# A change to a kernel

A Trainium2 kernel in raw Bass. Each change is traced through the code before it is run; then its result is given, and at the end why.

## The inputs

From the reference program:

~~~python
kernel_name = 'mk_gnn_resnorm_d2_gnn_r8_4d85a6'
~~~

The reference program's inputs, by name, type and shape:

~~~text
x: float32 [6250, 128]
src: int32 [200000]
dst: int32 [200000]
L0_gnn_W: float32 [128, 128]
L0_gnn_att: float32 [1, 4, 64]
L1_gnn_linA_w: float32 [3, 128, 256]
L1_gnn_linA_b: float32 [3, 128]
L1_gnn_linB_w: float32 [3, 1, 128]
L1_gnn_linB_b: float32 [3, 1]
L1_gnn_lin_w: float32 [3, 128, 256]
L1_gnn_lin_b: float32 [3, 128]
L1_gnn_gamma: float32 [2, 128]
L1_gnn_beta: float32 [2, 128]
L1_gnn_final_w: float32 [128, 128]
L1_gnn_final_b: float32 [128]
~~~

## The kernel

This version passes the check below. Parts that the changes do not touch are left out, as marked.

~~~python
from contextlib import ExitStack, contextmanager
import numpy as np
import concourse.bass as bass
from concourse import mybir
F32 = mybir.dt.float32
I32 = mybir.dt.int32
BF16 = mybir.dt.bfloat16
ALU = mybir.AluOpType
ACT = mybir.ActivationFunctionType
P = 128
T = 4
GE = P * T
W = 32
S = 3
# ... lines 15 to 24 left out
C_ID, C_A2, C_A1, C_LH, C_LP, C_B, C_AB = (P * n for n in range(7))
C_BB, C_LB, C_GA, C_BE = (P * 7 + n for n in range(4))
PW = P * 7 + 4
# ... lines 28 to 34 stand in the diff
PREP_MORE = PREP_WA + 4
def reached(k0, off, n, done=None):
    if done is not None and not done["ahead"]:
        return False
    return not isinstance(k0, int) or k0 + off >= n
def node_steps(eng, turns, order, per=BU):
    def step(turn, off, new=True):
# ... lines 42 to 45 left out
        for off in range(per):
            step(turn, off)
    with eng.Fori(2, turns) as turn:
        for off in range(per):
            step(turn, off)
    for off in range(max(lag for lag, stage in order)):
        step(turns, off, new=False)
class Window:
    def __init__(self, g, node, n, w, q, k):
        self.g, self.node, self.n, self.w, self.q, self.k = g, node, n, w, q, k
def gnn_kernel(nc, x, src, dst, W0, att, linA_w, linA_b, linB_w, linB_b, lin_w, lin_b, gamma, beta, final_w, final_b,
               out):
    N, D = x.shape
    E = src.shape[0]
    L = linA_w.shape[0]
    assert D == P and N % (NB * BU) == 0 and N % (CH * BU) == 0
    CQ = 4
    QP = -(-E // (GE * CQ))
    NG = QP * CQ
    assert NG % U == 0 and QP <= P and L * 4 * D + D <= U * T * 2 * D - N // NB * D
    QW = GE * CQ
    QF = E // QW
# ... lines 68 to 71 left out
    AC = max(NA, N // NB * TW // 2)
    C = D // H
    NW = 1 + 2 * H + 7 + 3 * L - 2
# ... lines 75 to 85 stand in the diff
        def sb(name, shape, dt=F32):
            return ctx.enter_context(nc.sbuf_tensor(name, shape, dt))
        def sem(name):
            return ctx.enter_context(nc.semaphore(name))
        PS = [ctx.enter_context(nc.psum_tensor(f"ps{n}", [P, 512], F32)) for n in range(8)]
        xT = sb("xT", [P, N])
        mh = sb("mh", [P, NA])
        acc = sb("acc", [P, 2, AC])
        hT = mh[:, 0:N]
        dstI = acc[0:QP, 0, 0:QW].bitcast(I32)
        srcI = acc[0:QP, 0, QW:2 * QW].bitcast(I32)
# ... lines 97 to 102 stand in the diff
        per_group = sb("per_group", [P, NG], I32)
        base_sb = per_group[0:1, :]
# ... lines 105 to 110 left out
        baseF = sb("baseF", [P, CQ])
        baseI = sb("baseI", [P, CQ], I32)
        moreF = sb("moreF", [P, CQ])
        moreI = sb("moreI", [P, 2, CQ], I32)
# ... lines 115 to 121 stand in the diff
        selw = sb("selw", [P, 4, T * W])
        selT16 = selT.bitcast(BF16)[:, :, 0:GE]
        awin = sb("awin", [S * W, 4, D], BF16)
        junk = sb("junk", [P, GE])
        weighted = sb("weighted", [P, 4, T * D])
        R = weighted[:, 0:2, :]
        ex = weighted[:, 2:4, :]
        mx = sb("mx", [P, 4, 2])
        sm = sb("sm", [P, 4, S, 2])
        sm16 = sb("sm16", [P, 4, S - 1, 2], BF16)
        rhs16 = sb("rhs16", [P, 2, S, 2 * H], BF16)
        dg = sb("dg", [P, 2, S, W], BF16)
# ... lines 134 to 136 left out
        mnew = sb("mnew", [P, 2, W])
        dd = sb("dd", [P, 4, 2 * W])
# ... lines 139 to 145 stand in the diff
        tbl = room(0, TW)
        xblk = room(BU * TW, D)
        atile = room(BL * TW, D)
        hblk = room(BL * TW + BU * D, NB)
        rows_all = acc[:, :, :].rearrange("p s n -> p (s n)")
        a3_all = acc[:, :, :].bitcast(BF16).rearrange("p s n -> p (s n)")
        si_all = weighted[:, :, :].rearrange("p a b -> p (a b)")[:, 0:NT * BU * H]
        yblk = atile[:, :, 0:NB]
        gblk = ring[:, 5:8, :].rearrange("p a b -> p (a b)")[:,
# ... lines 155 to 167 left out
        cur = sb("cur", [P, PW])
# ... lines 169 to 180 left out
        ident16 = sb("ident16", [P, P], BF16)
        iotaR = sb("iotaR", [P, W, S])
        selr = ring[:, 0:4, :].bitcast(BF16)[:, :, 0:T * W * S].rearrange("p b (t m) -> p b t m", t=T)
# ... lines 184 to 198 left out
        zeros16 = sb("zeros16", [W, S * D], BF16)
# ... lines 200 to 203 left out
        prep = sem("prep")
        weightsT_ps = sem("weightsT_ps")
        weightsT_kept = sem("weightsT_kept")
# ... lines 207 to 212 stand in the diff
        more_loaded = sem("more_loaded")
        more_copied = sem("more_copied")
# ... lines 215 to 230 left out
        gat_sems = {name: sem(f"gat_{name}") for name in (
                    "selT sel pen sjT mx dg mxs ma hi r1 mid r2 e8s den den4 rhs e8 mnew dd mkept ex "
                    "ee R nd tt acc").split()}
        gat_sems["al"] = [sem(f"gat_al{n}") for n in range(4)]
        mp_sems = {name: sem(f"mp_{name}") for name in (
                    "selT sel rep hk hidden part logit gate selw agg acc").split()}
        gat = dict(ahead=True, rows=lambda k, off: (gathered[off % U], 8 * k + 64 * (off // U + 1)),
                              window=lambda k, off: (win_in[off % 4], 8 * k + 32 * (off // 4 + 1)), **gat_sems)
        mp = dict(ahead=True, rows=lambda k, off: (gathered[off % U], 8 * k + (8 * NG + 64 * (off // U + 1))),
# ... lines 240 to 280 left out
        l_stats = sem("l_stats")
        l_bn = sem("l_bn")
# ... lines 283 to 288 stand in the diff
        f_st = sem("f_st")
        f_mv = sem("f_mv")
# ... lines 291 to 295 left out
        def nodes(turn, off, per=BU):
            return bass.ds(turn * (per * NB) + off * NB, NB)
# ... lines 298 to 301 left out
        def row(turn, off, width, lo, n=D):
            return bass.ds(turn * (BL * width) + (off * width + lo), n)
        def chunk(turn, off):
            return bass.ds(turn * (BU * CH) + off * CH, CH)
        block = ctx.enter_context(nc.Block())
        def windows_before(eng, q):
            eng.wait_ge(x_total, L + 1)
            return eng.value_load(windows[0:1, bass.ds(q, 1)], min_val=0, max_val=MAXW)
# ... lines 310 to 327 left out
        def _(sp):
            sp.wait_ge(pads_filled, 2)
            for tile, lst in ((dstI, dst), (srcI, src)):
                sp.dma_start(tile[0:QF, :], lst[0:QF * QW].rearrange("(q e) -> q e", e=QW)).then_inc(edges_loaded, 16)
                sp.dma_start(tile[QF:QF + 1, 0:E - QF * QW],
                             lst[QF * QW:E].rearrange("(q e) -> q e", q=1)).then_inc(edges_loaded, 16)
            def col(ap):
                return ap.rearrange("(p o) -> p o", o=1)
            with nc.allow_non_contiguous_dma(reason="columns of small weights"):
# ... lines 337 to 345 left out
                sp.dma_start(params[:, :, C_B:C_B + D],
# ... lines 347 to 352 left out
                        sp.dma_start(params[:, l, C_GA:C_GA + 1], col(gamma[l, :])).then_inc(weights_loaded, 16)
                        sp.dma_start(params[:, l, C_BE:C_BE + 1], col(beta[l, :])).then_inc(weights_loaded, 16)
# ... lines 355 to 360 stand in the diff
            sp.dma_start(SI[N * H:NA * H, :].rearrange("(n h) o -> n (h o)", h=H),
                         zeros[:, :]).then_inc(pads_stored, 16)
            with sp.Fori(0, NT) as it:
                for u in range(BU):
                    sp.wait_ge(tbl_made, it * (3 * BU) + (3 * u + 3))
                    sp.dma_start(T0[bass.ds(it * (NB * BU) + u * NB, NB), :],
                                 tbl[0:NB, u, 0:TW]).then_inc(tbl_out[u], 16)
                sp.dma_start(SI[bass.ds(it * (NB * BU * H), NB * BU * H), :]
                             .rearrange("(b n h) o -> n b (h o)", h=H, n=NB),
                             si_all[0:NB, bass.ds(it * (BU * H), BU * H)]
                             .rearrange("n (b h) -> n b h", h=H)).then_inc(si_out, 16)
            sp.wait_ge(prep, PREP_MORE)
            sp.dma_start(MORE.rearrange("o (q c) -> (o q) c", c=CQ), moreI[0:QP, 1, :]).then_inc(more_stored, 16)
            sp.wait_ge(more_stored, 16)
# ... lines 375 to 387 stand in the diff
                gat_window(0, off)
            with sp.Fori(1, NG // U) as turn:
                k0 = turn * U
                for off in range(U):
                    gat_window(k0, off)
# ... lines 393 to 399 stand in the diff
                n, u = turn * BL, off % BU
                if reached(n, off, BU):
# ... lines 402 to 404 left out
            sp.wait_ge(gat["acc"], NG)
            node_steps(sp, NT // 2, ((0, load_x),), BL)
            with sp.Fori(0, L) as l:
                kl = l * NG
                km = kl + windows_before(sp, l)
                with sp.Fori(0, NT // 2) as it:
                    for half in range(2):
                        sp.wait_ge(l_rows, l * (NT * BU) + it * BL + (half * BU + BU))
                        sp.wait_ge(l_hrows, l * (NT * BU) + it * BL + (half * BU + BU))
                        sp.dma_start(T1[bass.ds(it * (NB * BL) + half * NB * BU, NB * BU), :]
# ... lines 415 to 417 left out
                with sp.Fori(0, NT // 2) as it:
                    for half in range(2):
                        sp.wait_ge(l_alo, l * (NT * BU) + it * BL + (half * BU + BU))
                        sp.dma_start(A3[bass.ds(it * (NB * BL) + half * NB * BU, NB * BU), :]
                                     .rearrange("(b n) c -> n b c", n=NB),
                                     a3_all[0:NB, row(it, half * BU, S * D, 0, BU * S * D)]
                                     .rearrange("n (b c) -> n b c", c=S * D)).then_inc(a_out[half], 16)
# ... lines 425 to 427 left out
                def window(k0, off):
                    base = sp.value_load(base_sb[0:1, bass.ds(k0 + off, 1)], min_val=0, max_val=N - 1)
                    if reached(k0, off, 4):
                        sp.wait_ge(mp["hk"], km + k0 + (off - 3))
                    sp.dma_start(awin[:, off % 4, :],
                                 A3[bass.ds(base, W), :].rearrange("n (s d) -> (n s) d",
                                     s=S)).then_inc(win_in[off % 4], 16)
# ... lines 435 to 438 left out
                    for off in range(U):
                        window(k0, off)
# ... lines 441 to 447 stand in the diff
            with sp.Fori(0, NT) as it:
                for u in range(BU):
                    sp.wait_ge(f_out, it * BU + (u + 1))
                    sp.dma_start(out[bass.ds(it * (NB * BU) + u * NB, NB), :],
# ... lines 452 to 455 left out
        def _(pool):
            pool.iota(iotaI, pattern=[[1, IW]], base=0, channel_multiplier=0).then_inc(iotas_made, 1)
# ... lines 458 to 463 stand in the diff
                u = off % U
                if freed is not None:
# ... lines 466 to 468 left out
                for t in range(T):
                    pool.indirect_dma_start(
                        out=G[:, u, width * t:width * (t + 1)], out_offset=None, in_=table,
                        in_offset=bass.IndirectOffsetOnAxis(ap=idx[:, T * u + t:T * u + t + 1], axis=0),
                    ).then_inc(gathered[u], 16)
            def gather_extra(table, at):
                pool.wait_ge(x_idx, at.w + 1)
                pool.sem_inc(waited, 1)
                for t in range(T):
                    pool.indirect_dma_start(
                        out=G[:, 0, TW * t:TW * (t + 1)], out_offset=None, in_=table,
                        in_offset=bass.IndirectOffsetOnAxis(ap=xidx[:, t:t + 1], axis=0)).then_inc(x_rows, 16)
# ... lines 481 to 497 left out
            with pool.Fori(0, L) as l:
                kl = l * NG
                km = kl + windows_before(pool, l)
# ... lines 501 to 511 left out
        def _(act):
# ... lines 513 to 515 left out
            for l in range(L):
                act.wait_ge(weightsT_ps, l + 2)
                nc.scalar.copy(params[:, l, C_A2:C_A2 + 4 * D], PS[1 + l][:, :]).then_inc(weightsT_kept, 1)
            def table_xT(turn, off):
# ... lines 520 to 524 left out
                nc.scalar.copy(hblk[:, u, :], PS[u][:, 0:NB]).then_inc(xT_blk, 1)
            def table_save(turn, off):
                act.wait_ge(xT_blk, turn * BU + (off + 1))
                nc.scalar.copy(xT[:, nodes(turn, off)], hblk[:, off % BU, :]).then_inc(xT_saved, 1)
            node_steps(act, NT, ((1, table_xT), (2, table_save)))
            def copy_idx(k0, off):
                nc.scalar.copy(idx[:, T * (off % U):T * (off % U) + T],
                               idx_all[:, bass.ds(k0 * T + off * T, T)]).then_inc(idx_ready, 1)
            act.wait_ge(prep, PREP_IDX)
            for off in range(LOOKAHEAD):
                copy_idx(0, off)
            def gat_pen(k0, off, done=gat):
                if reached(k0, off, 2, done):
                    act.wait_ge(done["mx"], k0 + (off - 1))
                act.wait_ge(done["selT"], k0 + (off + 1))
                nc.scalar.activation(pen[:, off % 2, :], selT16[:, off % 4, :], ACT.Identity, bias=negbig[:, 0:1],
                                     scale=BIG).then_inc(done["pen"], 1)
            def gat_den4(k0, off, done=gat):
# ... lines 543 to 545 left out
                nc.scalar.copy(den4[:, off % 2, :], PS[6 + off % 2][0:H, 0:W]).then_inc(done["den4"], 1)
# ... lines 547 to 576 left out
            def copy_idx_extra(at):
                act.wait_ge(x_free, at.w + (at.q + 1))
                nc.scalar.copy(xidx[:, :], idx_all[:, bass.ds(at.g * T, T)]).then_inc(x_idx, 1)
# ... lines 580 to 583 left out
            def ln_block(turn, off):
# ... lines 585 to 587 left out
                nc.scalar.copy(gblk[:, off % BU, :, :], acc[:, :, nodes(turn, off, BL)]).then_inc(ln_blk, 1)
# ... lines 589 to 595 left out
            def ln_to_x1(turn, off):
                act.wait_ge(ln_x1T, turn * BL + (off + 1))
                nc.scalar.copy(xT[:, nodes(turn, off, BL)], PS[spare(off)][:, 0:NB]).then_inc(ln_x1, 1)
            def ln_to_h(turn, off):
                nc.scalar.copy(hT[:, nodes(turn, off, BL)], PS[spare(off)][:, 0:NB]).then_inc(ln_h, 1)
            act.wait_ge(gat["acc"], NG)
            node_steps(act, NT // 2, ((0, ln_block), (7, ln_sqrt), (10, ln_to_x1), (10, ln_to_h)), BL)
            with act.Fori(0, L) as l:
                kl = l * NG
                km = kl + windows_before(act, l)
# ... lines 606 to 608 left out
                def keep(turn, off):
                    act.wait_ge(l_blk, turn * BL + lb + (off + 1))
                    nc.scalar.copy(hT[:, nodes(turn, off, BL)], hblk[:, off % BU, :]).then_inc(l_kept, 1)
                def h_rows(turn, off):
                    n, u = turn * BL + lb, off % BU
                    act.wait_ge(l_tab_ps, n + (off + 1))
                    nc.scalar.copy(rows_all[0:NB, row(turn, off, TW, 0)], PS[u][0:NB, 0:D]).then_inc(l_hrows, 1)
# ... lines 616 to 621 left out
                def a_high(turn, off):
                    act.wait_ge(l_a_ps, turn * BL + lb + (off + 1))
                    nc.scalar.copy(a3_all[0:NB, row(turn, off, S * D, 0)], PS[off % BU][0:NB, 0:D]).then_inc(l_ahi, 1)
                def a_middle(turn, off):
                    act.wait_ge(l_arem, turn * BL + lb + (off + 1))
                    nc.scalar.copy(a3_all[0:NB, row(turn, off, S * D, D)], atile[0:NB, off % BU, :]).then_inc(l_amid, 1)
# ... lines 628 to 630 left out
                node_steps(act, NT // 2, ((2, a_high), (4, a_middle)), BL)
                def mp_selT(k0, off, done=mp):
                    if reached(k0, off, 4, done):
                        act.wait_ge(done["hk"], km + k0 + (off - 3))
                    act.wait_ge(done["rep"], kl + k0 + (off + 1))
                    nc.scalar.copy(selT16[0:S * W, off % 4, :], PS[4 + off % 2][0:S * W, :]).then_inc(done["selT"], 1)
                def gate_of(k0, off, done=mp):
                    act.wait_ge(done["logit"], km + k0 + (off + 1))
                    nc.scalar.activation(gate[:, off % 4, :], logit[:, off % 4, :], ACT.Sigmoid,
                                         bias=cur[:, C_BB:C_BB + 1]).then_inc(done["gate"], 1)
                def step(k0, off, new=True):
                    if new:
                        mp_selT(k0, off)
                    if reached(k0, off, U - LOOKAHEAD) and new:
# ... lines 645 to 657 left out
                def relu(turn, off):
                    act.wait_ge(l_emb_ps, turn * BU + l * (CT * BU) + (off + 1))
                    nc.scalar.activation(hT[:, chunk(turn, off)], PS[off % BU][:, 0:CH], ACT.Relu,
                                         bias=cur[:, C_LB:C_LB + 1]).then_inc(l_emb, 1)
# ... lines 662 to 680 left out
        def _(dve):
# ... lines 682 to 685 left out
            def then(ins):
                done[0] += 1
                ins.then_inc(prep, 1)
                dve.wait_ge(prep, done[0])
# ... lines 690 to 699 left out
            then(v.tensor_scalar(ident[:, :], iotaF[:, 0:P], pF[:, 0:1], None, ALU.is_equal))
            assert done[0] == PREP_IDENT
            then(v.tensor_copy(ident16[:, :], ident[:, :]))
            then(v.tensor_copy(iotaR[:, :, :], iotaF[:, 0:W].unsqueeze(2).to_broadcast([P, W, S])))
            then(v.tensor_scalar(headrep[:, :], blkF, pF[:, 2:3], None, ALU.is_equal))
            then(v.tensor_scalar(rep4[:, :], blkF[0:H, :], pF[0:H, 0:1], None, ALU.is_equal))
            then(v.tensor_scalar(dh[:, :], iotaF[:, 0:H], pF[:, 2:3], None, ALU.is_equal))
            then(v.tensor_scalar(dn[:, :], iotaF[:, 0:W], pF[:, 1:2], None, ALU.is_equal))
            then(v.tensor_scalar(dhc[:, :], iotaF[:, 0:H], pF[:, 3:4], None, ALU.is_equal))
            then(v.tensor_scalar(dsel[:, :], iotaF[:, 0:H], float(C), pF[:, 0:1], ALU.mult, ALU.is_equal))
# ... lines 710 to 716 left out
            assert done[0] == PREP_CONST
            dve.wait_ge(edges_loaded, 64)
            then(v.tensor_copy(dstF, dstI))
            dst_g = dstF.rearrange("q (c e) -> q c e", c=CQ)
            then(v.tensor_reduce(moreF[0:QP, :], dst_g, mybir.AxisListType.X, ALU.min))
            then(v.tensor_single_scalar(baseF[0:QP, :], moreF[0:QP, :], float(N - 1), ALU.min))
            then(v.tensor_copy(baseI[0:QP, :], baseF[0:QP, :]))
# ... lines 724 to 729 stand in the diff
                for t in range(T):
                    dve.wait_ge(edgesT_ps, n * T + t + 1)
                    then(v.tensor_copy(dest[:, 0:NG * T].rearrange("p (q c t) -> p t c q", c=CQ, t=T)[:, t, :, :],
                                       PS[4 + t][:, :].rearrange("p (c q) -> p c q", c=CQ)[:, :, 0:QP]))
            then(v.tensor_copy(idx_all[:, NG * T:(NG + LOOKAHEAD) * T], idx_all[:, 0:LOOKAHEAD * T]))
            assert done[0] == PREP_IDX
            dve.wait_ge(weights_loaded, 16 * NW)
            then(v.tensor_scalar(ablk[:, 0:H], dhc[:, :], acol[:, 0:1], None, ALU.mult))
            then(v.tensor_scalar(ablk[:, H:2 * H], dhc[:, :], acol[:, 1:2], None, ALU.mult))
# ... lines 739 to 741 left out
            assert done[0] == PREP_WT
# ... lines 743 to 746 left out
            assert done[0] == PREP_WA
            then(v.scalar_tensor_tensor(dstF, relF, float(N), relF, ALU.is_lt, ALU.mult))
            then(v.tensor_reduce(moreF[0:QP, :], dst_g, mybir.AxisListType.X, ALU.max))
            then(v.tensor_copy(moreI[0:QP, 0, :], moreF[0:QP, :]))
            then(v.tensor_single_scalar(moreI[0:QP, 1, :], moreI[0:QP, 0, :], 5, ALU.arith_shift_right))
            assert done[0] == PREP_MORE
            def table_x(turn, off):
# ... lines 754 to 756 left out
                v.tensor_single_scalar(xblk[0:NB, u, :].unsqueeze(1), xall[0:NB, bass.ds(n + off, 1), :], 0.0,
                                       ALU.add).then_inc(x_blk, 1)
            def table_rows(turn, off):
# ... lines 760 to 764 left out
                v.tensor_single_scalar(tbl[0:NB, u, D:2 * D].rearrange("n (w h) -> n w h", h=H),
                                       PS[u][0:NB, P + D:P + D + H].unsqueeze(1).to_broadcast([NB, W, H]), 0.0,
                                       ALU.add).then_inc(tbl_made, 1)
                v.tensor_single_scalar(si_all[0:NB, bass.ds(n * H + off * H, H)], PS[u][0:NB,
# ... lines 769 to 778 left out
            for q in range(L + 1):
                v.tensor_single_scalar(windows[0:1, q:q + 1], shift[32:33, :], float(q), ALU.mult).then_inc(x_total, 1)
            base, held = {}, {}
            base_regs = [dve.alloc_register(f"base{n}") for n in range(2 * U)]
            def load_bases(k0, lo, hi):
                regs = base_regs[0:hi - lo]
                dve.load(regs, base_sb[0:1, bass.ds(k0 + lo, hi - lo)])
                for n, reg in enumerate(regs):
                    base[lo + n] = dve.snap(reg, min_val=0, max_val=N - 1)
            iotaW = iotaF[:, 0:W].unsqueeze(1).to_broadcast([P, T, W])
            def make_sel(k0, off, made):
                rel4 = rel_all[:, bass.ds(k0 * T + off * T, T)].unsqueeze(2).to_broadcast([P, T, W])
# ... lines 791 to 799 stand in the diff
                    dve.wait_ge(done["pen"], k0 + (off - 3))
                dve.wait_ge(*done["window"](k0, off))
                make_selT(k0, off, selT16, P, pF[:, 1:2], done["selT"])
            def gat_sel(k0, off, done=gat):
                if reached(k0, off, U, done):
                    dve.wait_ge(done["nd"], k0 + (off - U + 1))
                make_sel(k0, off, done["sel"])
# ... lines 807 to 821 left out
            def gat_ma(k0, off, done=gat):
                m = mx[:, off % 4, :]
                dve.wait_ge(done["mxs"], k0 + (off + 1))
                v.scalar_tensor_tensor(sm[:, off % 4, 0, 1:2], m[:, 1:2], SLOPE, m[:, 1:2], ALU.mult,
# ... lines 826 to 840 left out
            def gat_rhs(k0, off, done=gat):
# ... lines 842 to 845 left out
                v.tensor_tensor(rhs16[:, off % 2, :, :].rearrange("p s (a h) -> p s a h", h=H),
                                dh[:, :].unsqueeze(1).unsqueeze(1).to_broadcast([P, S, 2, H]),
                                m.unsqueeze(3).to_broadcast([P, S, 2, H]), ALU.mult).then_inc(done["rhs"], 1)
                v.tensor_tensor(dg[:, off % 2, :, :], dn[:, :].unsqueeze(1).to_broadcast([P, S, W]),
                                m[:, :, 1:2].to_broadcast([P, S, W]), ALU.mult).then_inc(done["dg"], 1)
# ... lines 851 to 897 left out
            def gat_R(k0, off, done=gat):
# ... lines 899 to 901 left out
                v.tensor_tensor(R[:, off % 2, :].rearrange("p (t c) -> p t c", t=T), Grows[:, off % U, :, 0:D],
                                ex[:, off % 2, :].rearrange("p (t c) -> p t c", t=T), ALU.mult).then_inc(done["R"], 1)
            def gat_tt(k0, off, done=gat):
# ... lines 905 to 910 left out
                if reached(k0, off, 1, done):
                    dve.wait_ge(done["acc"], k0 + off)
                v.tensor_tensor(t2[:, 1, :, :], nd, e[:, 1:2, :].to_broadcast([P, 2, W]),
                    ALU.mult).then_inc(done["tt"], 1)
                v.tensor_tensor(t2[:, 0, :, :], held["run"], e[:, 0:1, :].to_broadcast([P, 2, W]),
                                ALU.mult).then_inc(done["tt"], 1)
            def gat_acc(k0, off, done=gat):
                t2 = tt[:, off % 2, :, :].rearrange("p a (s n) -> p a s n", s=2)
                dve.wait_ge(done["tt"], 2 * k0 + (2 * off + 2))
                v.tensor_tensor(held["run"], t2[:, 0, :, :], t2[:, 1, :, :], ALU.add).then_inc(done["acc"], 1)
# ... lines 921 to 942 left out
            def make_extra_sel(at, tile, rows, node, selT_done, sel_done, window):
                v.tensor_single_scalar(shift[:, :], iotaF[:, bass.ds(at.k + 1, 1)], float(W),
                    ALU.mult).then_inc(x_shift, 1)
                dve.wait_ge(x_shift, at.w + 1)
                v.tensor_scalar(xrel[:, :], rel_all[:, bass.ds(at.g * T, T)], shift[:, 0:1], None,
# ... lines 948 to 954 stand in the diff
                                xrel[:, :].unsqueeze(2).to_broadcast([P, T, W]), ALU.is_equal).then_inc(sel_done, 1)
            dve.wait_ge(gat["acc"], NG)
# ... lines 957 to 975 left out
            with extra_windows(dve, 0) as at:
                now, k0 = one_by_one(gat_sems, at.w), NG + at.n
                dve.wait_ge(x_free, at.w + (at.q + 1))
                base[0] = at.node
                make_extra_sel(at, selT16, P, pF[:, 1:2], now["selT"], now["sel"], now["window"](0, 0))
# ... lines 981 to 984 left out
                dve.wait_ge(now["acc"], k0 + 1)
# ... lines 986 to 999 left out
            def ln_divide(turn, off):
# ... lines 1001 to 1004 left out
                v.tensor_tensor(grows[0:NB, u, :].rearrange("n (h c) -> n h c", h=H),
                                PS[u][0:NB, 0:D].rearrange("n (h c) -> n h c", h=H),
                                dens[0:NB, u, 1, :].unsqueeze(2).to_broadcast([NB, H, C]), ALU.mult).then_inc(ln_gat, 1)
# ... lines 1008 to 1026 left out
            def ln_scale(turn, off):
# ... lines 1028 to 1031 left out
                v.tensor_scalar(x1rows[0:NB, u, :], grows[0:NB, u, :], bmv[0:NB, u, 0:1], brs[0:NB, u, :],
                                ALU.subtract, ALU.mult).then_inc(ln_rows, 1)
# ... lines 1034 to 1038 left out
            with dve.Fori(0, L) as l:
                kl = l * NG
                km = kl + windows_before(dve, l)
                dve.wait_ge(l_bn, l * 4 + 1)
                v.tensor_copy(cur[:, :], params[:, bass.ds(l, 1), :].rearrange("p o c -> p (o c)")).then_inc(l_cur, 1)
# ... lines 1044 to 1053 left out
                def c_rows(turn, off):
                    n = turn * BL + lb
                    dve.wait_ge(l_tab_ps, n + (off + 1))
                    v.tensor_tensor(rows_all[0:NB, row(turn, off, TW, D)], PS[spare(off)][0:NB, 0:D],
                                    cur[0:NB, C_AB:C_AB + D], ALU.add).then_inc(l_rows, 1)
# ... lines 1059 to 1065 left out
                def a_rest(turn, off):
# ... lines 1067 to 1070 left out
                    v.tensor_tensor(atile[0:NB, u, :], PS[u][0:NB, 0:D], a3_all[0:NB, row(turn, off, S * D, 0)],
                                    ALU.subtract).then_inc(l_arem, 1)
                def a_low(turn, off):
                    dve.wait_ge(l_amid, turn * BL + lb + (off + 1))
                    v.tensor_tensor(a3_all[0:NB, row(turn, off, S * D, 2 * D)], atile[0:NB, off % BU, :],
                                    a3_all[0:NB, row(turn, off, S * D, D)], ALU.subtract).then_inc(l_alo, 1)
                dve.wait_ge(l_tab_ps, lb + NT * BU)
                dve.wait_ge(l_kept, lb + NT * BU)
                dve.sem_inc(waited, 1)
                node_steps(dve, NT // 2, ((5, a_low), (0, again), (3, a_rest)), BL)
                for half in range(2):
# ... lines 1082 to 1093 stand in the diff
                        dve.wait_ge(done["logit"], km + k0 + (off - 1))
                    dve.wait_ge(done["hk"], km + k0 + (off + 1))
                    v.tensor_tensor(pen[:, off % 2, :].rearrange("p (t c) -> p t c", t=T),
                                    PS[off % 2][:, :].rearrange("p (t c) -> p t c", t=T),
                                    Grows[:, off % U, :, D:2 * D], ALU.add).then_inc(done["hidden"], 1)
                def mp_logit(k0, off, done=mp):
                    if reached(k0, off, 1, done):
                        dve.wait_ge(done["logit"], km + k0 + off)
                    if reached(k0, off, 4, done):
                        dve.wait_ge(done["gate"], km + k0 + (off - 3))
# ... lines 1104 to 1110 stand in the diff
                    dve.wait_ge(done["gate"], km + k0 + (off + 1))
                    if done["ahead"]:
                        one = selr[:, off % 4, :, 0:W * S:S]
                    else:
                        one = sel[:, 0, :].rearrange("p (t n) -> p t n", t=T)
                    v.tensor_tensor(selw[:, off % 4, :].rearrange("p (t n) -> p t n", t=T), one,
                                    gate[:, off % 4, :].unsqueeze(2).to_broadcast([P, T, W]),
                                    ALU.mult).then_inc(done["selw"], 1)
                def mp_E(k0, off, done=mp):
                    run = acc[:, 0, bass.ds(base[off], W)]
                    dve.wait_ge(done["agg"], km + k0 + (off + 1))
                    if reached(k0, off, 1, done):
                        dve.wait_ge(done["acc"], km + k0 + off)
                    v.tensor_tensor(run, run, PS[2 + off % 2][:, 0:W], ALU.add).then_inc(done["acc"], 1)
                mp_order = ((0, mp_sel), (1, mp_hidden), (4, mp_E), (1, mp_logit), (2, mp_C))
                def step(k0, off, new=True):
                    for lag, stage in mp_order:
                        if reached(k0, off, lag) and (new or off < lag):
# ... lines 1129 to 1134 stand in the diff
                    k0 = turn * U
                    load_bases(k0, -U, U)
# ... lines 1137 to 1141 left out
                dve.wait_ge(mp["acc"], km + NG)
                dve.sem_inc(x_free, 1)
                with extra_windows(dve, l + 1) as at:
                    now, k0 = one_by_one(mp_sems, at.w), NG + at.n
                    dve.wait_ge(x_free, at.w + (at.q + 1))
                    base[0] = at.node
                    make_extra_sel(at, selT16, S * W, pF[0:S * W, 5:6], now["selT"], now["sel"], now["window"](0, 0))
                    for stage in (mp_hidden, mp_logit, mp_C, mp_E):
                        stage(k0, 0, now)
                    dve.wait_ge(now["acc"], km + k0 + 1)
                    dve.sem_inc(x_free, 1)
                def emb_stats(turn, off):
                    dve.wait_ge(l_emb, turn * BU + l * (CT * BU) + (off + 1))
                    v.bn_stats(stats[:, bass.ds(turn * BU + off, 1), :].rearrange("p o s -> p (o s)"),
# ... lines 1156 to 1163 left out
                v.tensor_tensor(bn[:, 0:1], mv[:, 3:4], cur[:, C_GA:C_GA + 1], ALU.mult).then_inc(l_bn, 1)
                dve.wait_ge(l_bn, l * 4 + 4)
                v.tensor_tensor(mv[:, 2:3], mv[:, 0:1], bn[:, 0:1], ALU.mult).then_inc(l_ms, 1)
                dve.wait_ge(l_ms, l + 1)
                v.tensor_tensor(bn[:, 1:2], cur[:, C_BE:C_BE + 1], mv[:, 2:3], ALU.subtract).then_inc(l_bn, 1)
# ... lines 1169 to 1191 left out
            def f_shift(turn, off):
                u = off % BU
                dve.wait_ge(f_rs, turn * BL + (off + 1))
                v.scalar_tensor_tensor(bnm[0:NB, u, :], bmv[0:NB, u, 0:1], -1.0, brs[0:NB, u, :], ALU.mult,
                                       ALU.mult).then_inc(f_nm, 1)
# ... lines 1197 to 1199 left out
        def _(pe):
            mm, tr = nc.tensor.matmul, nc.tensor.transpose
            pe.wait_ge(prep, PREP_IDENT)
# ... lines 1203 to 1209 left out
            for n, lst in enumerate((relF, srcF)):
                pe.wait_ge(prep, (PREP_REL, PREP_SRC)[n])
                for t in range(T):
                    if n:
                        pe.wait_ge(prep, PREP_SRC + t + 1)
# ... lines 1215 to 1219 left out
            pe.wait_ge(prep, PREP_WT)
            mm(PS[0][:, 2 * D:2 * D + 2 * H], WT[:, :], ablk[:, :], start=True, stop=True).then_inc(wa_ps, 1)
            pe.wait_ge(prep, PREP_WA)
# ... lines 1223 to 1229 left out
            def table_gat(turn, off):
                n, u = turn * BU, off % BU
                pe.wait_ge(xT_blk, n + (off + 1))
                mm(PS[u][0:NB, P:P + D + 2 * H], hblk[:, u, :], rhs0[:, :], start=True, stop=True).then_inc(t0_ps, 1)
            node_steps(pe, NT, ((1, table_turn), (2, table_gat)))
            def gat_sjT(k0, off, done=gat):
                if reached(k0, off, 2, done):
                    pe.wait_ge(done["mx"], k0 + (off - 1))
                pe.wait_ge(*done["rows"](k0, off))
# ... lines 1239 to 1241 left out
            def gat_e8(k0, off, done=gat):
# ... lines 1243 to 1246 left out
                pe.wait_ge(done["selT"], k0 + (off + 1))
# ... lines 1248 to 1255 left out
            def gat_den(k0, off, done=gat):
# ... lines 1257 to 1259 left out
                pe.wait_ge(done["sel"], k0 + (off + 1))
# ... lines 1261 to 1293 left out
            def ln_turn(turn, off):
# ... lines 1295 to 1299 left out
                mm(PS[u][0:NB, P:P + H], gblk[:, u, 1, :], dsel[:, :], start=True, stop=True).then_inc(ln_numT, 1)
# ... lines 1301 to 1309 left out
            with pe.Fori(0, L) as l:
                kl = l * NG
                km = kl + windows_before(pe, l)
# ... lines 1313 to 1315 left out
                def table(turn, off):
# ... lines 1317 to 1323 left out
                    mm(PS[spare(off)][0:NB, 0:D], hblk[:, u, :], cur[:, C_A2:C_A2 + D], start=True, stop=True)
                    tr(PS[u][0:NB, 0:D], hblk[:, u, :], ident[:, :]).then_inc(l_tab_ps, 1)
                node_steps(pe, NT // 2, ((1, table),), BL)
                def table_a(turn, off):
# ... lines 1328 to 1331 left out
                    mm(PS[u][0:NB, 0:D], hblk[:, u, :], cur[:, C_A1:C_A1 + D], start=True,
                        stop=True).then_inc(l_a_ps, 1)
                pe.wait_ge(l_hrows, lb + NT * BU)
                pe.sem_inc(waited, 1)
                node_steps(pe, NT // 2, ((1, table_a),), BL)
                def mp_rep(k0, off, done=mp):
                    if reached(k0, off, 2, done):
                        pe.wait_ge(done["selT"], km + k0 + (off - 1))
                    pe.wait_ge(done["sel"], km + k0 + (off + 1))
                    for t in range(T):
                        i = mm(PS[4 + off % 2][0:S * W, P * t:P * t + P], selr[:, off % 4, t, :], ident16[:, :],
                               start=True, stop=True)
                    i.then_inc(done["rep"], 1)
                def mp_hk(k0, off, done=mp):
                    if reached(k0, off, 2, done):
                        pe.wait_ge(done["hidden"], km + k0 + (off - 1))
                    pe.wait_ge(*done["window"](kl + k0, off))
                    pe.wait_ge(done["selT"], km + k0 + (off + 1))
                    for t in range(T):
                        i = mm(PS[off % 2][:, D * t:D * t + D], selT16[0:S * W, off % 4, P * t:P * t + P],
                               awin[:, off % 4, :], start=True, stop=True)
                    i.then_inc(done["hk"], 1)
                def mp_agg(k0, off, done=mp):
                    if reached(k0, off, 2, done):
                        pe.wait_ge(done["acc"], km + k0 + (off - 1))
                    pe.wait_ge(done["selw"], km + k0 + (off + 1))
                    for t in range(T):
                        i = mm(PS[2 + off % 2][:, 0:W], Grows[:, off % U, t, 0:D], selw[:, off % 4, W * t:W * t + W],
# ... lines 1360 to 1378 left out
                pe.wait_ge(mp["acc"], km + NG)
# ... lines 1380 to 1419 left out
~~~

## The check

Each version is built for the chip and then run in the instruction-level simulator with its race detector on. The run must end, and the outputs must be finite and agree with the reference within bounds. A version can fail by a data race, a semaphore race, a deadlock, NaN or inf, wrong values, a read of memory that it has not written, or a refusal by the build. The simulator fills memory that was never written with NaN and refuses most reads of bytes that still belong to an earlier tile.

## Change 1, to the kernel above

~~~diff
--- before.py
+++ after.py
@@ -28,7 +28,8 @@
 PREP_IDENT = 10
 PREP_CONST = PREP_IDENT + 15
 PREP_REL = PREP_CONST + 5
-PREP_SRC = PREP_REL + 1
+PREP_REL16 = PREP_REL + 1
+PREP_SRC = PREP_REL16 + 1
 PREP_IDX = PREP_SRC + 2 * T + 1
 PREP_WT = PREP_IDX + 4
 PREP_WA = PREP_WT + 4
@@ -75,11 +76,13 @@
     IW = N // W + 2
     MAXW = (L + 1) * NG * (N // W)
     PADDST = 16 * N
+    NONE16 = 255.0
     T0 = nc.dram_tensor("gat_rows", (N, TW), F32, kind="Internal").ap()
     SI = nc.dram_tensor("gat_si", (NA * H, 1), F32, kind="Internal").ap()
     T1 = nc.dram_tensor("mp_rows", (N, TW), F32, kind="Internal").ap()
     A3 = nc.dram_tensor("mp_dst_rows", (NA, S * D), BF16, kind="Internal").ap()
     REL = nc.dram_tensor("rel_dst", (NG, GE), F32, kind="Internal").ap()
+    REL16 = nc.dram_tensor("rel_dst16", (NG, GE), BF16, kind="Internal").ap()
     MORE = nc.dram_tensor("more_windows", (1, NG), I32, kind="Internal").ap()
     BASE = nc.dram_tensor("window_base", (1, NG), I32, kind="Internal").ap()
     with ExitStack() as ctx:
@@ -97,6 +100,7 @@
         dstF = acc[0:QP, 1, 0:QW]
         srcF = acc[0:QP, 1, QW:2 * QW]
         relF = mh[0:QP, 0:QW]
+        rel16 = acc[0:QP, 0, 2 * QW:3 * QW].bitcast(BF16)[:, 0:QW]
         idx_all = sb("idx_all", [P, (NG + LOOKAHEAD) * T], I32)
         rel_all = sb("rel_all", [P, NG * T])
         idx = sb("idx", [P, U * T], I32)
@@ -115,7 +119,8 @@
         G = sb("G", [P, U, T * TW])
         Grows = G[:, :, :].rearrange("p u (t c) -> p u t c", t=T)
         ring = sb("ring", [P, 8, GE])
-        relbc = ring[:, 0:4, :]
+        relbc = ring[:, 0, :]
+        relbc16 = ring[:, 0:4, :].bitcast(BF16)[:, :, 0:GE]
         selT = ring[:, 4:8, :]
         pen = sb("pen", [P, 2, GE])
         sel = sb("sel", [P, U, T * W])
@@ -139,7 +144,9 @@
         ee = sb("ee", [P, 4, 2 * W])
         tt = sb("tt", [P, 2, 2, 2 * W])
         logit = sb("logit", [P, 4, T])
-        gate = sb("gate", [P, 4, T])
+        wP = PS[6][:, 0:D]
+        gate = PS[6][:, D:D + 4 * T].rearrange("p (b t) -> p b t", b=4)
+        iotaP = PS[6][:, 2 * D:2 * D + W * S]
         flat = ring[:, :, :].rearrange("p a b -> p (a b)")
         def room(lo, width):
             return flat[:, lo:lo + BU * width].rearrange("p (u c) -> p u c", u=BU)
@@ -207,6 +214,7 @@
         wa_ps = sem("wa_ps")
         edgesT_ps = sem("edgesT_ps")
         rel_stored = sem("rel_stored")
+        rel16_stored = sem("rel16_stored")
         base_stored = sem("base_stored")
         base_loaded = sem("base_loaded")
         more_stored = sem("more_stored")
@@ -283,6 +291,7 @@
         l_ms = sem("l_ms")
         l_sd = sem("l_sd")
         l_clear = sem("l_clear")
+        l_consts = sem("l_consts")
         f_lin = sem("f_lin")
         f_y = sem("f_y")
         f_yT = sem("f_yT")
@@ -355,6 +364,8 @@
             sp.wait_ge(prep, PREP_REL)
             sp.dma_start(BASE.rearrange("o (q c) -> (o q) c", c=CQ), baseI[0:QP, :]).then_inc(base_stored, 16)
             sp.dma_start(REL.rearrange("(q c) e -> q (c e)", c=CQ), relF).then_inc(rel_stored, 16)
+            sp.wait_ge(prep, PREP_REL16)
+            sp.dma_start(REL16.rearrange("(q c) e -> q (c e)", c=CQ), rel16).then_inc(rel16_stored, 16)
             sp.wait_ge(base_stored, 16)
             sp.dma_start(base_sb[:, :], BASE).then_inc(base_loaded, 16)
             sp.dma_start(A3[N:NA, :], zeros16[:, :]).then_inc(pads_stored, 16)
@@ -375,13 +386,14 @@
             sp.dma_start(more, MORE).then_inc(more_loaded, 16)
             sp.wait_ge(base_loaded, 16)
             sp.wait_ge(rel_stored, 16)
+            sp.wait_ge(rel16_stored, 16)
             sp.wait_ge(pads_stored, 32)
             sp.wait_ge(si_out, 16 * NT)
             def gat_window(k0, off):
                 base = sp.value_load(base_sb[0:1, bass.ds(k0 + off, 1)], min_val=0, max_val=N - 1)
                 if reached(k0, off, 4):
                     sp.wait_ge(gat["rhs"], k0 + (off - 3))
-                sp.dma_start(relbc[:, off % 4, :], REL[bass.ds(k0 + off, 1), :].rearrange("o e -> (o e)")
+                sp.dma_start(relbc16[:, off % 4, :], REL16[bass.ds(k0 + off, 1), :].rearrange("o e -> (o e)")
                              .partition_broadcast(P)).then_inc(win_in[off % 4], 16)
                 sp.dma_start(sm[:, off % 4, 0, 0:1], SI[bass.ds(base * H, W * H), :]).then_inc(win_in[off % 4], 16)
             for off in range(U):
@@ -393,7 +405,7 @@
             with extra_windows(sp, 0) as at:
                 sp.wait_ge(x_free, at.w + (at.q + 1))
                 sp.sem_inc(waited, 1)
-                sp.dma_start(relbc[:, 0, :], REL[bass.ds(at.g, 1), :].rearrange("o e -> (o e)")
+                sp.dma_start(relbc, REL[bass.ds(at.g, 1), :].rearrange("o e -> (o e)")
                              .partition_broadcast(P)).then_inc(x_win, 16)
                 sp.dma_start(sm[:, 0, 0, 0:1], SI[bass.ds(at.node * H, W * H), :]).then_inc(x_win, 16)
             def load_x(turn, off):
@@ -441,7 +453,7 @@
                 with extra_windows(sp, l + 1) as at:
                     sp.wait_ge(x_free, at.w + (at.q + 1))
                     sp.sem_inc(waited, 1)
-                    sp.dma_start(relbc[0:S * W, 0, :], REL[bass.ds(at.g, 1), :].rearrange("o e -> (o e)")
+                    sp.dma_start(relbc[0:S * W, :], REL[bass.ds(at.g, 1), :].rearrange("o e -> (o e)")
                                  .partition_broadcast(S * W)).then_inc(x_win, 16)
                     sp.dma_start(awin[:, 0, :],
                                  A3[bass.ds(at.node, W), :].rearrange("n (s d) -> (n s) d", s=S)).then_inc(x_win, 16)
@@ -458,6 +470,7 @@
             pool.iota(pI[:, 0:1], pattern=[[1, 1]], base=0, channel_multiplier=1).then_inc(iotas_made, 1)
             pool.wait_ge(prep, PREP_MORE)
             pool.wait_ge(rel_stored, 16)
+            pool.wait_ge(rel16_stored, 16)
             nc.gpsimd.memset(acc[:, :, :], 0.0).then_inc(acc_cleared, 1)
             nc.gpsimd.memset(mh[:, :], -BIG).then_inc(acc_cleared, 1)
             def gather(table, width, k0, off, before, freed):
@@ -724,6 +737,9 @@
             then(v.tensor_tensor(relF.rearrange("q (c e) -> q c e", c=CQ), dst_g,
                                  baseF[0:QP, :].unsqueeze(2).to_broadcast([QP, CQ, GE]), ALU.subtract))
             assert done[0] == PREP_REL
+            then(v.tensor_single_scalar(rel16.rearrange("q (c t p) -> q c p t", c=CQ, t=T),
+                                        relF.rearrange("q (c p t) -> q c p t", c=CQ, t=T), NONE16, ALU.min))
+            assert done[0] == PREP_REL16
             then(v.tensor_copy(srcF, srcI))
             assert done[0] == PREP_SRC
             for n, dest in enumerate((rel_all, idx_all)):
@@ -791,9 +807,8 @@
                 v.tensor_tensor(sel[:, off % U, :].rearrange("p (t n) -> p t n", t=T), iotaW, rel4,
                                 ALU.is_equal).then_inc(made, 1)
             def make_selT(k0, off, tile, rows, node, made):
-                v.tensor_scalar(tile[0:rows, off % 4, :].rearrange("n (t p) -> n p t", t=T),
-                                relbc[0:rows, off % 4, :].rearrange("n (p t) -> n p t", t=T),
-                                node, None, ALU.is_equal).then_inc(made, 1)
+                v.tensor_scalar(tile[0:rows, off % 4, :], relbc16[0:rows, off % 4, :], node, None,
+                                ALU.is_equal).then_inc(made, 1)
             def gat_selT(k0, off, done=gat):
                 if reached(k0, off, 4, done):
                     dve.wait_ge(done["e8"], k0 + (off - 3))
@@ -948,7 +963,7 @@
                                 ALU.subtract).then_inc(x_rel, 1)
                 dve.wait_ge(*window)
                 v.tensor_scalar(tile[0:rows, 0, :].rearrange("n (t p) -> n p t", t=T),
-                                relbc[0:rows, 0, :].rearrange("n (p t) -> n p t", t=T),
+                                relbc[0:rows, :].rearrange("n (p t) -> n p t", t=T),
                                 shift[0:rows, 0:1], node, ALU.subtract, ALU.is_equal).then_inc(selT_done, 1)
                 dve.wait_ge(x_rel, at.w + 1)
                 v.tensor_tensor(sel[:, 0, :].rearrange("p (t n) -> p t n", t=T), iotaW,
@@ -1082,12 +1097,14 @@
                     dve.wait_ge(a_out[half], l * (8 * NT) + 8 * NT)
                 dve.sem_inc(waited, 1)
                 v.memset(acc[:, 0, 0:NA], 0.0).then_inc(l_clear, 1)
+                v.tensor_copy(wP, cur[:, C_B:C_B + D]).then_inc(l_consts, 1)
+                v.tensor_copy(iotaP, iotaR[:, :, :].rearrange("p n s -> p (n s)")).then_inc(l_consts, 1)
                 def mp_sel(k0, off, done=mp):
                     if reached(k0, off, 4, done):
                         dve.wait_ge(done["rep"], kl + k0 + (off - 3))
                     rel4 = rel_all[:, bass.ds(k0 * T + off * T, T)].unsqueeze(2).to_broadcast([P, T, W * S])
-                    v.tensor_tensor(selr[:, off % 4, :, :], iotaR[:, :, :].rearrange("p n s -> p (n s)").unsqueeze(1)
-                                    .to_broadcast([P, T, W * S]), rel4, ALU.is_equal).then_inc(done["sel"], 1)
+                    v.tensor_tensor(selr[:, off % 4, :, :], iotaP.unsqueeze(1).to_broadcast([P, T, W * S]), rel4,
+                                    ALU.is_equal).then_inc(done["sel"], 1)
                 def mp_hidden(k0, off, done=mp):
                     dve.wait_ge(*done["rows"](kl + k0, off))
                     if reached(k0, off, 2, done):
@@ -1104,7 +1121,7 @@
                     dve.wait_ge(done["hidden"], km + k0 + (off + 1))
                     for t in range(T):
                         v.scalar_tensor_tensor(junk[:, P * t:P * t + P], pen[:, off % 2, P * t:P * t + P], 0.0,
-                                               cur[:, C_B:C_B + D], ALU.max, ALU.mult,
+                                               wP, ALU.max, ALU.mult,
                                                accum_out=logit[:, off % 4, t:t + 1]).then_inc(
                                                    done["logit"] if t == T - 1 else done["part"], 1)
                 def mp_C(k0, off, done=mp):
@@ -1129,6 +1146,7 @@
                             stage(k0, off - lag)
                 load_bases(0, 0, U)
                 dve.wait_ge(l_clear, l + 1)
+                dve.wait_ge(l_consts, 2 * l + 2)
                 for off in range(U):
                     step(0, off)
                 with dve.Fori(1, NG // U) as turn:
~~~

### Trace

1. Hunks in order.
 - `PREP_REL16` is inserted, so `PREP_SRC` and later constants move by one.
 - `NONE16 = 255.0`; DRAM `REL16` (NG, GE) in BF16.
 - `rel16` is a view of `acc[0:QP, 0, 2*QW:3*QW]`.
 - `relbc` shrinks to `ring[:, 0, :]`; `relbc16` is a BF16 view of ring slots 0 to 3.
 - `gate` leaves SBUF for `PS[6]` columns 128 to 143; `wP` takes columns 0 to 127 and `iotaP` columns 256 to 351.
 - Semaphores `rel16_stored` and `l_consts` are added.
 - SP stores `rel16`, waits for it, and loads `relbc16`; the two extra-window loads name `relbc`.
 - Pool waits `rel16_stored` before clearing `acc`.
 - DVE makes `rel16`; `make_selT` reads `relbc16`; `make_extra_sel` reads the new `relbc`.
 - DVE fills `wP` and `iotaP` once per layer, `mp_sel` reads `iotaP`, `mp_logit` reads `wP`, and DVE waits `l_consts`.

2. Prep count. `assert done[0] == PREP_REL`, then one `then(...)`, then `assert done[0] == PREP_REL16`, then one `then` for `srcF`, which meets `PREP_SRC = PREP_REL16 + 1`. Every later constant is built from `PREP_SRC`, so the shift of one carries through. PE's `PREP_SRC + t + 1` follows as well. The count closes.

3. Does the permutation still match? Before, `tile` at (t, p) took `relbc` at p*T+t. Now `rel16` at (t, p) takes `relF` at (p, t), that is p*4+t, and `make_selT` copies positions straight across. For t=1, p=2 both read element 9. Equal.

4. Is BF16 exact enough? `relF` is dst minus the group's minimum, so it is not negative, apart from the clamp of the base to N-1 for pad-only groups, which makes it larger. After `min` with 255 every value is an integer up to 255, which 8 significant bits hold. Window nodes are below W=32, so 255 matches none. Further windows use F32 `REL` through `relbc`, which is not clamped. Values hold.

5. Space of `rel16`. GE=512 and QW=2048, so the slice is named 4096 to 6144, of which the first 1024 words are used (2048 BF16). `AC = max(NA, N // NB * TW // 2)` depends on NA, NB and TW, whose lines are left out, so the bound is left open here. No overlap with `dstI` (0 to 2047), `srcI` (2048 to 4095) or the second half of `acc`.

6. Lifetime of `rel16`. SP waits `PREP_REL16`, then stores with `rel16_stored` +16. Pool's `pool.wait_ge(rel16_stored, 16)` stands before `memset(acc...)`, so the store has landed before the clear. SP's own `sp.wait_ge(rel16_stored, 16)` stands before the first `REL16` read. One increment of 16 meets both waits. Ordered.

7. `relbc16` slots. Slot b lies in the low half of `ring[:, b, :]`, a subset of the old bytes. Reuse for k=4 waits `gat["rhs"]` at 2-3+... for off=4: k0+1, which is group 0's `rhs`, downstream of its selT on DVE. `win_in` still rises by 32 per group, since two loads remain. The extra-window load overwrites slot 0 only after `x_free`. Readers of `relbc` take `[0:rows, :]`, now two-dimensional, and the rearrange `"n (p t) -> n p t"` fits.

8. Operand legality in PSUM. `mp_sel` reads `iotaP` (PSUM) and `rel4` (SBUF). `mp_logit` reads `pen` (SBUF) and `wP` (PSUM). `mp_C` reads `one` (SBUF) and `gate` (PSUM). The Trainium skill's PSUM page allows VectorE one tensor input from PSUM; each has exactly one. All writes there are F32: `wP`, `iotaP` and `gate`. Columns end at 352 of 512. Legal.

9. First write before first read. `v.tensor_copy(wP, ...)` and `v.tensor_copy(iotaP, ...)` raise `l_consts` by 2 per layer; `dve.wait_ge(l_consts, 2 * l + 2)` precedes `step(0, off)`. For l=0 the wait is 2, for l=1 it is 4. Earlier PE table writes are done by `dve.wait_ge(l_tab_ps, lb + NT * BU)`. In the printed mp stages PE writes banks off%2, 2+off%2 and 4+off%2, never 6. The constants are not overwritten there.

10. Slot reuse of `gate`. ACT writes slot k%4 after `done["logit"]` of k. DVE issues `mp_logit(k)` at step k+1, after `mp_C(k-4)` at step k-2. So the byte-level reuse is safe, and `mp_C(k)` waits `done["gate"]` of k. The bytes are ordered.

11. Is the bank ordered too? ACT's `gate_of` writes `PS[6]` on all 128 partitions. DVE reads `PS[6]` in three stages, and these touch other columns of the same bank. DVE order is `((0, mp_sel), (1, mp_hidden), (4, mp_E), (1, mp_logit), (2, mp_C))`. Take step 5 of layer 0, first turn:
 - sel(5) reads `iotaP`, then hidden(4), E(1), then logit(4), whose last part raises `logit` to 5.
 - ACT's `act.wait_ge(done["logit"], km + k0 + (off + 1))` is now met for k=4, and it may write `gate` slot 0 in bank 6.
 - DVE goes on to C(3), which waits `gate` to 4 only, and reads bank 6.
 - Step 6: sel(6) waits `rep` for group 2 and reads bank 6 through `iotaP`.
 - logit(5) needs `gate` of at least 5-3=2 and reads `wP` in bank 6. C(4) is the first to wait for `gate` 5.

12. So between logit(4) and C(4) DVE has C(3), sel(6) and four logit reads of bank 6, and nothing orders them with ACT's write of gate 4. Could another wait close it? `hidden(5)` waits `hk` and gathered rows, and sel(6) waits `rep`; `rep` comes from PE after selT, not after gate. `E(2)` waits `agg` of group 2, which follows selw(2) and hence gate 2, not gate 4. None reaches gate 4.

13. Middle and last trips repeat this: with k0=U, the same offsets hold, and in the drain logit(last) is followed at once by C(last-1) without a wait on gate(last). The extra windows run one at a time, so `mp_C` waits for its gate and no overlap arises there.

14. Does sharing a bank with disjoint columns matter? The Trainium skill's PSUM page states that ScalarE and VectorE accesses to one bank and 32-partition quadrant at once collide, disjoint columns included, and that the hardware does not arbitrate. Before the change `gate`, `iotaR` and `cur` were in SBUF, where this rule does not exist. The printed passing stages keep engines on separate banks by parity, as in `PS[spare(off)]` for DVE and `PS[u]` for ACT.

15. Weighing. Counts, permutation, precision and operand legality close. The bound of `rel16` in `acc` stays unformed. The fault found is bank 6: ACT's gate write has no order against DVE's reads of `iotaP`, `wP` and the preceding gate, in every group from early in layer 0. The forecast is a PSUM bank conflict reported as a data race.

Verdict before the run: it fails with a data race (chance of passing: 22 in 100).

### Result

The version failed with a data race.

~~~text
PsumBankConflict: PSUM bank conflict (core 0): Activation WRITE(ps6) and the earlier DVE READ(ps6) both use PSUM bank 6, partitions 0-31, and nothing orders them: the earlier instruction is DVE instruction #10673 and engine Activation is only synchronized with DVE instructions through #10672.
Prior Instruction I-8078 : DVE TensorTensor out=[dt.bfloat16@ring_set+2048:[[8192, 128], [1, 384]]] in=[dt.float32@ps6_set+256:[[512, 128], [0, 4], [1, 96]], dt.float32@rel_all_set+8:[[1568, 128], [1, 4], [0, 96]]] op=AluOpType.is_equal  update:S[mp_sel]++1
Current Instruction I-4023 : ACT Activation wait:S[mp_logit]>=R[Activation_tmp_4020] out=[dt.float32@ps6_set+128:[[512, 128], [1, 4]]] in=[dt.float32@logit_set:[[16, 128], [1, 4]], dt.float32@cur_set+896:[[900, 128], [1, 1]], 1, 0] func=ActivationFunctionType.Sigmoid  update:S[mp_gate]++1
~~~

## Trying a fix

Steps 11 and 12 found it. ACT I-4023 writes `gate` slot 0 (`ps6_set+128`) knowing DVE only through #10672, the last part of logit(0); #10673 is sel(2), reading `iotaP` at `ps6_set+256`. Another bank would still collide with `mp_C`; only `gate` must return to SBUF.

~~~diff
--- before.py
+++ after.py
@@ -146,5 +146,5 @@
         logit = sb("logit", [P, 4, T])
         wP = PS[6][:, 0:D]
-        gate = PS[6][:, D:D + 4 * T].rearrange("p (b t) -> p b t", b=4)
+        gate = sb("gate", [P, 4, T])
         iotaP = PS[6][:, 2 * D:2 * D + W * S]
         flat = ring[:, :, :].rearrange("p a b -> p (a b)")
~~~

With `gate` in SBUF, ACT writes no bank 6 in the message stage, while `wP` and `iotaP` are written and read by DVE alone there. The gate waits are unchanged and order its bytes. The 64 bytes per partition were allocated before the change, so space should close. The remaining risk is bank 6 in left-out table, embedding or later-layer stages, where PE or ACT may meet the constants; the waits on `l_tab_ps` and `mp["acc"]` likely cover it. Chance of passing: 88 in 100.

The patched version passed the check.

The run shows that moving `gate` alone is enough for the check; the patched version was not run on a chip. The patch cures it and gives up `gate` in PSUM. "only `gate` must return to SBUF" is too strong: two banks other than bank 6, alternating by group parity, would do, since C(k) precedes logit(k+2), but both would have to be free in the message stage, where PE already writes banks 0 to 5. The forecast's "likely cover it" guessed at left-out lines.

## Why change 1 failed

The rule that decides is on the Trainium skill's PSUM page and in the message: ScalarE and VectorE meeting in one bank and quadrant collide, disjoint columns included. Before the change `gate`, `iotaR` and `cur` were in SBUF, where only the bytes had to be ordered, and they were. A chip is harmed when the two accesses overlap in time (not run).

The trace in hindsight. The forecast was right and by the real cause: steps 11 and 12 decided it. They traced groups 4 to 6; the message shows the same gap already at the first gate.

Step 14 is false in "keep engines on separate banks by parity, as in `PS[spare(off)]` for DVE and `PS[u]` for ACT". That split holds for `c_rows` and `h_rows`, but not for the printed stages in general: ACT's `ln_to_x1` reads `PS[spare(off)]` too, and DVE's `ln_divide` reads `PS[u]`.

Step 5 left the bound of `rel16` open because the sizes are left out; the patched version keeps that view and passed, so it fits there. Step 9's claim about earlier table writes rests partly on left-out lines; the patched version keeps `wP` and `iotaP` in bank 6, and its run reported no conflict.

To carry over. When operands move from SBUF into one PSUM bank, list every engine that touches that bank and check that any two accesses by different engines to the same 32-partition quadrant of it are ordered, reads against reads included. This covers accesses at other columns and those that one engine issues after the semaphore the other waits on.
